# A change to a kernel

A Trainium2 kernel in raw Bass. Each change is traced through the code before it is run; then its result is given, and at the end why.

## The inputs

The reference program's inputs, by name, type and shape:

~~~text
x: float32 [8, 256, 128]
ctx_768: float32 [8, 1601, 96]
L0_attn_norm_w: float32 [128]
L0_attn_Wq: float32 [128, 128]
L0_attn_bq: float32 [128]
L0_attn_Wk: float32 [128, 128]
L0_attn_bk: float32 [128]
L0_attn_Wv: float32 [128, 128]
L0_attn_bv: float32 [128]
L0_attn_Wo: float32 [128, 128]
L0_attn_bo: float32 [128]
L0_xattn_Wq: float32 [128, 128]
L0_xattn_bq: float32 [128]
L0_xattn_Wkv: float32 [96, 256]
L0_xattn_bkv: float32 [256]
L0_xattn_Wo: float32 [128, 128]
L0_xattn_bo: float32 [128]
L0_ffn_positions: int32 [128]
L0_ffn_theta: float32 [32]
L0_ffn_gamma1: float32 [128]
L0_ffn_gamma2: float32 [128]
L0_ffn_q_w: float32 [128, 1024]
L0_ffn_q_b: float32 [1024]
L0_ffn_k_w: float32 [128, 1024]
L0_ffn_k_b: float32 [1024]
L0_ffn_v_w: float32 [128, 1024]
L0_ffn_v_b: float32 [1024]
L0_ffn_o_w: float32 [1024, 128]
L0_ffn_o_b: float32 [128]
L0_ffn_router_w: float32 [128, 31]
L0_ffn_router_b: float32 [31]
L0_ffn_sh_w1: float32 [128, 128]
L0_ffn_sh_b1: float32 [128]
L0_ffn_sh_w2: float32 [128, 128]
L0_ffn_sh_b2: float32 [128]
L0_ffn_re_w1: float32 [31, 128, 128]
L0_ffn_re_b1: float32 [31, 128]
L0_ffn_re_w2: float32 [31, 128, 128]
L0_ffn_re_b2: float32 [31, 128]
~~~

## The kernel

This version passes the check below. Parts that the changes do not touch are left out, as marked.

~~~python
import concourse.bass as bass
from concourse import mybir
from contextlib import ExitStack
F32 = mybir.dt.float32
BF16 = mybir.dt.bfloat16
ACT = mybir.ActivationFunctionType
ALU = mybir.AluOpType
AX = mybir.AxisListType
P = 128
B, T, D = 8, 256, 128
QT = T // P
H, HD = 16, D // 16
G, GH = 4, 4
SKV, DC = 1601, 96
MASKED = -1.0e30
PRODUCTS = [(0, 0), (0, 1), (0, 2), (1, 0), (1, 1), (2, 0)]
NP = len(PRODUCTS)
TWO_ONES = 1.0019378662109375
SHIFT_ROW = NP * HD
def build(nc, a, out):
    ctx = ExitStack()
    with ctx:
        def sb(name, shape, dt=F32):
            return ctx.enter_context(nc.sbuf_tensor(name, shape, dt))
        def sem(name):
            return ctx.enter_context(nc.semaphore(name))
        t = dict(
            x=sb("x_sb", [P, B * QT, D]),
            ident=sb("ident", [P, P]), identb=sb("identb", [P, P], BF16),
            mask_qk0=sb("mask_qk0", [P, 4, P], BF16), mask_qk1=sb("mask_qk1", [P, 2, 2 * P], BF16),
# ... lines 31 to 36 stand in the diff
                 msq=sb("msq", [P, QT]), rstd=sb("rstd", [P, QT]), xn=sb("xn", [P, QT, D]),
                 xr=sb("xr", [P, QT, D]), spare=sb("spare", [P, 1]))
        psum = ctx.enter_context(nc.psum_tensor("psum", [P, 8, 512], F32))
        own = SelfLoads(a, sb, sem)
        setup(nc, a, t, sem, own)
        tables = RotaryTables(nc, a, sb, sem)
        cross = CrossLoads(a, sb, sem)
        self_attention(nc, a, t, psum, s, tables, cross, own)
        tables.allocate_weights(sb, sem)
        cross_attention(nc, a, t, psum, s, cross, tables)
        t["an_cur"] = sb("an_cur", [P, QT, D])
        an_all = sb("an_all", [P, B * QT, D])
        experts_pre = ExpertLoads(a, sb, sem)
        rotary_attention(nc, a, t, psum, s, an_all, tables, experts_pre)
        d = dict(an=an_all, anT=sb("anT", [P, B * T]), gatesT=sb("gatesT", [32, B * T]), b1T=sb("b1T", [P, 32]), b2=experts_pre.b2,
                 gates=nc.dram_tensor("gates", [32, B * T], F32, kind="Internal").ap(), stored=sem("gates_stored"))
        gates_of_experts(nc, a, t, psum, d, experts_pre)
        experts(nc, a, t, psum, d, out, experts_pre)
def setup(nc, a, t, sem, own):
    with nc.Block() as block:
        x_loaded, cleared, idents = sem("x_loaded"), sem("cleared"), sem("idents")
        @block.sync
        def _(sp):
            sp.dma_start(t["x"][:], a["x"].rearrange("b (q p) d -> p (b q) d", p=P)).then_inc(x_loaded, 16)
            own.load(sp)
            sp.wait_ge(x_loaded, 16)
        @block.vector
        def _(dve):
            for name in ("ident", "identb", "mask_qk0", "mask_qk1", "mask_kq0", "mask_kq1"):
                nc.vector.memset(t[name][:], 0.0).then_inc(cleared, 1)
            nc.vector.memset(t["neg_half"][:], -0.5)
            nc.vector.memset(t["qst"].bitcast(F32)[:], 0.0)
            nc.vector.memset(t["kst"].bitcast(F32)[:, :, 0:T], TWO_ONES)
        @block.gpsimd
        def _(pool):
            pool.wait_ge(cleared, 6)
            for name in ("ident", "identb"):
# ... lines 74 to 81 left out
            nc.gpsimd.memset(t["kst"].bitcast(F32)[:, :, T:(SKV + 1) // 2], TWO_ONES)
# ... lines 83 to 89 left out
        ins = nc.vector.bn_aggr(s["mv"][:, q, :], s["stats"][:, q, :])
    link(ins)
    nc.vector.tensor_scalar_add(s["ve"][:], s["mv"][:, :, 1], eps).then_inc(var_ready, 1)
def layer_scale(nc, dve, link, x, s, rstd_ready, ready_at):
    dve.wait_ge(rstd_ready, ready_at)
    for q in range(QT):
        ins = nc.vector.tensor_scalar(s["xn"][:, q, :], x(q), s["mv"][:, q, 0:1], s["rstd"][:, q:q + 1],
                                      ALU.subtract, ALU.mult)
    link(ins)
def rms_stats(nc, link, s, eps, var_ready):
    for q in range(QT):
        link(nc.vector.bn_stats(s["stats"][:, q, :], s["xn"][:, q, :]))
    nc.vector.memset(s["spare"][:], 0.0)
    for q in range(QT):
        ins = nc.vector.bn_aggr(s["mv"][:, q, :], s["stats"][:, q, :])
    link(ins)
    link(nc.vector.tensor_tensor(s["msq"][:], s["mv"][:, :, 0], s["mv"][:, :, 0], ALU.mult))
    link(nc.vector.tensor_tensor(s["msq"][:], s["msq"][:], s["mv"][:, :, 1], ALU.add))
    nc.vector.tensor_scalar_add(s["ve"][:], s["msq"][:], eps).then_inc(var_ready, 1)
def rms_scale(nc, dve, link, s, weight, rstd_ready, ready_at):
    dve.wait_ge(rstd_ready, ready_at)
    for q in range(QT):
        ins = nc.vector.scalar_tensor_tensor(out=s["xr"][:, q, :], in0=s["xn"][:, q, :],
                                             scalar=s["rstd"][:, q:q + 1], in1=weight, op0=ALU.mult, op1=ALU.mult)
    link(ins)
def split3(nc, dve, link, parts, rest, src):
    link(nc.vector.tensor_copy(parts[0], src))
    link(nc.vector.tensor_tensor(rest, src, parts[0], ALU.subtract))
    link(nc.vector.tensor_copy(parts[1], rest))
    return nc.vector.tensor_tensor(parts[2], rest, parts[1], ALU.subtract)
def unit_heads(u):
    per, v = (4, u) if u < 4 else (2, u - 4)
    return [2 * k + v % 2 for k in range(per * (v // 2), per * (v // 2) + per)]
def column(h):
    return (h % 2) * (H // 2) + h // 2
def queries_of(qst, h, cols):
# ... lines 126 to 131 stand in the diff
        return stack[rows, slice(2 * tiles.start + i, 2 * tiles.stop, 2)]
    return stack[rows, tiles]
BOUNCES = 3
def bounce_parts(sp, scratch, parts, which, sem):
    n = parts.shape[2]
    if which == 0:
        copies = ((0, 3, parts[:, 0:1, :].to_broadcast([P, 3, n])), (3, 5, parts[:, 1:2, :].to_broadcast([P, 2, n])),
                  (5, 6, parts[:, 2:3, :]))
    else:
        copies = ((0, 3, parts), (3, 5, parts[:, 0:2, :]), (5, 6, parts[:, 0:1, :]))
    for lo, hi, src in copies:
        sp.dma_start(scratch[:, lo:hi, :], src).then_inc(sem, 16)
def load_stack(sp, stack, scratch, which, tiles, sem):
    n = scratch.shape[2]
    v = scratch.rearrange("(t i d) c n -> i (d c) t n", i=2, d=HD)
    for i in range(2):
        sp.dma_start(stack_rows(stack, which, i, 0, NP * HD, tiles)[:, :, 0:n], v[i, :, tiles]).then_inc(sem, 16)
CH, CD = 16, 64
UN = CH // 2
class RotaryTables:
    def __init__(self, nc, a, sb, sem):
        self.nc, self.a = nc, a
        self.w1, self.w2 = sb("c_w1", [P, 2, CH * CD]), sb("c_w2", [P, 2, CH * CD])
        self.tab = sb("c_tab", [P, 2, 2, T])
        self.bias, self.theta = sb("c_bias", [P, 2, 2, UN]), sb("c_theta", [P, 1])
        self.loaded, self.pos_set, self.own = sem("t_loaded"), sem("t_pos"), sem("t_own")
        self.reduced, self.made = sem("t_reduced"), sem("t_made")
    def allocate_weights(self, sb, sem):
        self.vw, self.ow = sb("c_vw", [D, CH * CD]), sb("c_ow", [P, UN, D])
        self.rows = sb("c_rows", [P, 3, D])
        self.vb = sb("c_vb", [P, CH * CD])
        self.w_loaded = sem("c_w_loaded")
    N_W = 6
    def load_weights(self, sp):
        a = self.a
        sp.dma_start(self.vw[:], a["L0_ffn_v_w"]).then_inc(self.w_loaded, 16)
        sp.dma_start(self.ow[:], a["L0_ffn_o_w"].rearrange("(j p) d -> p j d", p=P)).then_inc(self.w_loaded, 16)
        for n, name in enumerate(("gamma1", "gamma2", "o_b")):
            sp.dma_start(self.rows[:, n, :], a["L0_ffn_" + name].rearrange("(a d) -> a d", a=1).to_broadcast([P, D]))\
# ... lines 171 to 176 left out
    def load(self, sp):
# ... lines 178 to 180 left out
        with nc.allow_non_contiguous_dma(reason="biases are spread over partitions once"):
            for quarter in range(4):
                rows = slice(32 * quarter, 32 * quarter + 32)
                sp.dma_start(self.theta[rows, :], a["L0_ffn_theta"].rearrange("(p a) -> p a", a=1)).then_inc(self.loaded, 16)
                hh, par = quarter // 2, quarter % 2
                for m, name in enumerate(("q_b", "k_b")):
                    v = a["L0_ffn_" + name].rearrange("(j h f a) -> h a f j", j=UN, h=2, a=2)
                    for w in range(2):
                        sp.dma_start(self.bias[rows, m, w, :], v[hh, (par + w) % 2]).then_inc(self.loaded, 16)
# ... lines 190 to 192 left out
    def order_weights(self, pool):
        pool.wait_ge(self.loaded, 16 * self.N_LOADS)
        for m in range(2):
            v = self.raw[:, m, :].rearrange("p (g f a) -> p g a f", g=CH, a=2)
            for par in range(2):
                for dst, src in ((self.w1, par), (self.w2, 1 - par)):
                    self.nc.gpsimd.tensor_copy(dst[:, m, :].rearrange("p (g a f) -> p g a f", g=CH, a=2)[:, :, par], v[:, :, src])
# ... lines 200 to 234 left out
class SelfLoads:
    def __init__(self, a, sb, sem):
# ... lines 237 to 239 left out
        self.rows = sb("a_rows", [P, 3, D])
        self.w_loaded = sem("a_w_loaded")
    def load(self, sp):
        a = self.a
        for n, name in enumerate(("norm_w", "bv", "bo")):
            sp.dma_start(self.rows[:, n, :], a["L0_attn_" + name].rearrange("(a d) -> a d", a=1).to_broadcast([P, D]))\
# ... lines 246 to 250 left out
def self_attention(nc, a, t, psum, s, tables, cross, pre):
    ctx = ExitStack()
    with ctx:
        def sb(name, shape, dt=F32):
            return ctx.enter_context(nc.sbuf_tensor(name, shape, dt))
        def sem(name):
            return ctx.enter_context(nc.semaphore(name))
        w_nat, bqk, rows = pre.w_nat, pre.bqk, pre.rows
# ... lines 259 to 264 left out
        v_augs = [sb("a_v_aug%d" % j, [P, QT, H, 32]) for j in range(2)]
        mneg = sb("a_mneg", [P, QT, H])
        mparts = sb("a_mparts", [H, 2, T], BF16)
# ... lines 268 to 273 left out
        scratch = [[nc.dram_tensor("a_scratch%d%d" % (j, n), [P, NP, T], BF16, kind="Internal").ap() for n in range(2)]
                   for j in range(2)]
        ident, identb = t["ident"], t["identb"]
        qsts = [t["qst"], sb("a_q_stack1", [P, H, T], BF16)]
        ksts = [t["kst"][:, :, j * T:(j + 1) * T] for j in range(2)]
# ... lines 279 to 290 left out
        max_full, max_done = sem("a_max_full"), sem("a_max_done")
# ... lines 292 to 295 left out
        PER = {name: 2 * n for name, n in dict(
            item=3 + 1 + G + 2, norm=2, next=1, batch=1, stack=1, m=1, qk=1, unit=UNITS, scores=STEPS, values=STEPS, group=G,
# ... lines 298 to 311 left out
        def _(sp):
            T_ = Tally(PER)
            def bounce(j):
                sp.wait_ge(parts_ready, T_.up("next"))
                for which in range(2):
                    bounce_parts(sp, scratch[j][which], parts[:, :, which * T:which * T + T], which, bounced)
            def stack(j):
                sp.wait_ge(bounced, 2 * BOUNCES * 16 * T_.now("next"))
                for which, operand in enumerate((qsts[j], ksts[j])):
                    load_stack(sp, operand, scratch[j][which], which, slice(0, H // 2), stacked)
            def store_m(j):
                sp.wait_ge(m1_ready, T_.up("m"))
                for par in range(2):
                    for m in range(2):
                        sp.dma_start(stack_rows(qsts[j], 0, par, SHIFT_ROW + m, 1, slice(0, H // 2)), mparts[par * 8:par * 8 + 8, m, :])\
                            .then_inc(m_stacked, 16)
            def attend(b, j, more, further):
# ... lines 329 to 333 left out
                if further:
                    sp.wait_ge(st_full, T_.now("scores"))
                    sp.sem_inc(passed, 1)
                    stack(j)
            def begin():
                bounce(0)
                stack(0)
# ... lines 341 to 343 left out
                stack(1)
# ... lines 345 to 348 left out
        def _(pool):
# ... lines 350 to 355 left out
            def residual(b, j):
                pool.wait_ge(xr_ready, T_.up("next"))
                for q in range(QT):
                    nc.gpsimd.tensor_tensor(resid[:, j, q, :], s["xr"][:, q, :], rows[:, 2, :], ALU.add).then_inc(pool_own, 1)
# ... lines 360 to 378 left out
        def _(dve):
# ... lines 380 to 384 left out
            def norm(b, stage):
# ... lines 386 to 392 left out
                elif stage == 2:
                    rms_scale(nc, dve, own, s, rows[:, 0, :], rstd_ready, T_.up("norm"))
                    dve.sem_inc(xr_ready, 1)
            def item(kind, g=0):
# ... lines 397 to 401 left out
                elif kind == "m":
                    dve.wait_ge(m0_ready, T_.up("m"))
                    nc.vector.tensor_tensor(mparts[:, 1, :], prep[0:H, 0:T], mparts[:, 0, :], ALU.subtract)\
# ... lines 405 to 407 left out
                elif kind == "pv":
                    dve.wait_ge(prep_full, n)
                    o = prep[:, 0:2 * P].rearrange("p (q h c) -> p q h c", q=QT, h=GH)
                    own(nc.vector.reciprocal(rec[:], o[:, :, :, HD]))
                    nc.vector.tensor_tensor(
                        attn[:, :, 32 * g:32 * g + 32].rearrange("p q (h d) -> p q h d", h=GH), o[:, :, :, 0:HD],
                        rec[:].rearrange("p q (h a) -> p q h a", a=1).to_broadcast([P, QT, GH, HD]), ALU.mult)\
                        .then_inc(prep_free, 1)
                    if g == G - 1:
                        dve.wait_ge(prep_free, n)
                        for q in range(QT):
                            own(nc.vector.tensor_tensor(attn[:, q, :], attn[:, q, :], rows[:, 1, :], ALU.add))
# ... lines 420 to 432 left out
            def maxima(units):
                for u in units:
                    dve.wait_ge(max_full, T_.up("unit"))
# ... lines 436 to 464 left out
        def _(act):
# ... lines 466 to 468 left out
            def item(kind, j=0):
# ... lines 470 to 478 left out
                elif kind == "v":
                    act.wait_ge(prep_full, n)
                    nc.scalar.activation(v_augs[j][:, :, :, 0:HD],
                                         prep[:, 0:2 * D].rearrange("p (q h d) -> p q h d", q=QT, h=H), ACT.Copy)\
                        .then_inc(prep_free, 1)
                elif kind == "m":
                    act.wait_ge(prep_full, n)
                    nc.scalar.activation(mparts[:, 0, :], prep[0:H, 0:T], ACT.Copy).then_inc(m0_ready, 1)
# ... lines 487 to 501 left out
            def attend(b, j, more, further):
                for n in range(STEPS):
                    act.wait_ge(st_full, T_.up("scores"))
                    w = 2 * T if n % 2 == 0 else T
                    nc.scalar.activation(prob[:, n % 2, 0:2 * w].rearrange("p (a c) -> p a c", a=2),
                                         psum[:, 4 + 2 * (n % 2):6 + 2 * (n % 2), 0:w], ACT.Exp, scale=HD ** -0.5)\
# ... lines 508 to 520 left out
        def _(pe):
            T_ = Tally(PER)
            pe.wait_ge(w_loaded, 9 * 16)
            for n in range(4):
                last = nc.tensor.transpose(prep[:, n * D:(n + 1) * D], w_nat[:, n, :], ident[:])
            last.then_inc(wT_full, 1)
            pe.wait_ge(wT_free, 1)
            def item(kind):
                T_.up("item")
                wait(pe, prep_free, T_.now("item", 1))
                if kind == "x":
                    pe.wait_ge(xr_ready, T_.up("next"))
                    for q in range(QT):
                        last = nc.tensor.transpose(prep[:, q * P:(q + 1) * P], s["xr"][:, q, :], ident[:])
# ... lines 535 to 541 left out
                elif kind == "m":
                    pe.wait_ge(max_done, T_.now("unit"))
                    for q in range(QT):
                        last = nc.tensor.transpose(prep[0:H, q * P:(q + 1) * P], mneg[:, q, :], ident[:])
                elif kind == "pv":
                    pe.wait_ge(pv_copied, T_.up("group"))
                    for q in range(QT):
                        last = nc.tensor.transpose(prep[:, q * P:(q + 1) * P], pvs[:, q * P:(q + 1) * P], ident[:])
                elif kind == "attnT":
                    pe.wait_ge(attn_ready, T_.now("batch"))
                    for q in range(QT):
                        last = nc.tensor.transpose(prep[:, q * P:(q + 1) * P], attn[:, q, :], ident[:])
# ... lines 554 to 558 left out
            def scores_t(n, j):
# ... lines 560 to 564 left out
                for par in range(2):
                    nc.tensor.matmul(psum[:, 4 + 2 * (n % 2) + par, 0:2 * w], identb[:],
                                     t["mask_kq%d" % kt][:].rearrange("p h q -> p (h q)"), start=True, stop=False)
                for hh in range(GH):
                    h = g * GH + hh
                    dst = psum[:, 4 + 2 * (n % 2) + hh % 2, (hh // 2) * w:(hh // 2) * w + w]
                    last = nc.tensor.matmul(dst, keys_of(ksts[j], h, slice(kt * P, kt * P + P)),
                                            queries_of(qsts[j], h, slice(kt * P, T)), start=False, stop=(hh >= 2))
                last.then_inc(st_full, 1)
            def values(n, j):
# ... lines 575 to 579 left out
                for hh in range(GH):
                    c = (hh % 2) * 2 * w + (hh // 2) * w
                    last = nc.tensor.matmul(pv[32 * hh:32 * hh + 32, kt * P:T], v_augs[j][:, kt, g * GH + hh, :],
                                            prob[:, n % 2, c:c + w], start=(kt == 0), stop=(kt == 1),
                                            tile_position=(0, 32 * hh))
                last.then_inc(pv_done, 1)
            def maxima(units, j):
                for u in units:
                    if u == 0:
                        pe.wait_ge(stacked, T_.up("stack") * 4 * 16)
# ... lines 590 to 594 left out
                    for n, h in enumerate(heads):
                        last = nc.tensor.matmul(bank[:, n * keys:(n + 1) * keys], queries_of(qsts[j], h, slice(q * P, q * P + P)),
                                                keys_of(ksts[j], h, slice(0, keys)), start=False, stop=(n == len(heads) - 1))
                    last.then_inc(max_full, 1)
# ... lines 599 to 642 left out
CHUNKS = [(c * SKV // 4, (c + 1) * SKV // 4) for c in range(4)]
CW = max(e - s for s, e in CHUNKS)
UNITS_B = QT * GH * 4
M_STEP = 9
# ... lines 647 to 649 left out
def units_of_step(n):
    head = HEAD
    if n < M_STEP:
        lo, k = UNITS_B - head, M_STEP
        return [lo + u for u in range(n * head // k, (n + 1) * head // k)]
# ... lines 655 to 675 left out
class CrossLoads:
    def __init__(self, a, sb, sem):
# ... lines 678 to 681 left out
        self.rows = sb("b_rows", [P, 2, D])
# ... lines 683 to 685 left out
    def load(self, sp):
        a = self.a
        for dst, src in ((self.wq[:], a["L0_xattn_Wq"]), (self.wo[:], a["L0_xattn_Wo"]), (self.wkv[:], a["L0_xattn_Wkv"]),
                         (self.bq[:], a["L0_xattn_bq"].rearrange("(p a) -> p a", a=1)),
                         (self.bk[:], a["L0_xattn_bkv"][0:D].rearrange("(p a) -> p a", a=1)),
                         (self.rows[:, 0, :], a["L0_xattn_bkv"][D:2 * D].rearrange("(a d) -> a d", a=1).to_broadcast([P, D])),
                         (self.rows[:, 1, :], a["L0_xattn_bo"].rearrange("(a d) -> a d", a=1).to_broadcast([P, D]))):
            sp.dma_start(dst, src).then_inc(self.w_loaded, 16)
        self.load_ctx(sp, a["ctx_768"][0])
    def load_ctx(self, sp, src):
        sp.dma_start(self.ctx_sb[:, 0:KT - 1, :], src[0:(KT - 1) * P].rearrange("(k p) d -> p k d", p=P)).then_inc(self.ctx_loaded, 16)
        sp.dma_start(self.ctx_sb[0:tile_rows(KT - 1), KT - 1, :], src[(KT - 1) * P:SKV]).then_inc(self.ctx_loaded, 16)
def cross_attention(nc, a, t, psum, s, pre, tables):
    ctx = ExitStack()
    with ctx:
        def sb(name, shape, dt=F32):
            return ctx.enter_context(nc.sbuf_tensor(name, shape, dt))
        def sem(name):
            return ctx.enter_context(nc.semaphore(name))
        wq, wo, wkv, bq, bk, rows, ctx_sb = pre.wq, pre.wo, pre.wkv, pre.bq, pre.bk, pre.rows, pre.ctx_sb
        resid = sb("b_resid", [P, QT, D])
        xT = sb("b_xT", [P, T])
        qf, qrest = sb("b_qf", [P, T]), sb("b_qrest", [P, T])
        qparts = sb("b_qparts", [P, 3, T], BF16)
        ctxT = sb("b_ctxT", [DC, SKV])
        kf, krest = sb("b_kf", [P, 2, CW]), sb("b_krest", [P, 2, CW])
        zeros = sb("b_zeros", [P, CW])
        kparts = sb("b_kparts", [P, 3, SKV], BF16)
        v_new = sb("b_v_new", [P, KT, D])
        v_aug = sb("b_v_aug", [P, KT, H, 32])
        chunk_max = sb("b_chunk_max", [P, 2, QT, GH, 4])
        mneg = sb("b_mneg", [P, QT, GH])
        mparts = sb("b_mparts", [GH, 2, T], BF16)
        prob = sb("b_prob", [P, 2, GH * T])
        pvs = sb("b_pvs", [P, T])
        rec = sb("b_rec", [P, QT, GH])
        attn = sb("b_attn", [P, QT, D])
# ... lines 723 to 729 stand in the diff
        var_ready, rstd_ready, xn_ready = sem("b_var_ready"), sem("b_rstd_ready"), sem("b_xn_ready")
        dve_own, pool_own = sem("b_dve_own"), sem("b_pool_own")
        prep_full, prep_free = sem("b_prep_full"), sem("b_prep_free")
        ctx_loaded, ctx_used = pre.ctx_loaded, sem("b_ctx_used")
        kf_ready, k_split = sem("b_kf_ready"), sem("b_k_split")
        qf_ready, q_split = sem("b_qf_ready"), sem("b_q_split")
        q_bounced, k_bounced, stacked = sem("b_q_bounced"), sem("b_k_bounced"), sem("b_stacked")
        v_evacuated, v_placed = sem("b_v_evacuated"), sem("b_v_placed")
        max_full, max_done, mneg_ready = sem("b_max_full"), sem("b_max_done"), sem("b_mneg_ready")
        m0_ready, m1_ready, m_stacked = sem("b_m0_ready"), sem("b_m1_ready"), sem("b_m_stacked")
        st_full, exp_done, pv_done, pv_copied = sem("b_st_full"), sem("b_exp_done"), sem("b_pv_done"), sem("b_pv_copied")
        attn_ready, resid_ready, x_done = sem("b_attn_ready"), sem("b_resid_ready"), sem("b_x_done")
        passed = sem("b_passed")
        PER = dict(item=len(PREP_AT), step=4 * KT, unit=4 * UNITS_B, group=4, batch=1, kchunk=4, half=2,
                   stacked=8 * 16, m_stacked=4 * 64, dma=BOUNCES * 16, kdma=BOUNCES * 16, ctx=32, own_dve=NORM_LINKS + G + 2,
                   own_pool=4 * 2 + 2, mneg=4, vchunk=4, placed=2, out=1)
        N_W = pre.N_W
        block = ctx.enter_context(nc.Block())
        def parts_of_program(eng, tally, prologue, part):
            prologue()
            part(-1, 3, first=True, last=False)
            with eng.Fori(0, B - 2) as i:
                tally.enter(i)
                for r in range(4):
                    part(i, r, first=False, last=False)
                tally.leave(B - 2)
            for r in range(4):
                part(B - 2, r, first=False, last=False)
            for r in range(3):
                part(B - 1, r, first=False, last=True)
        @block.sync
        def _(sp):
            T_ = Tally(PER)
            def load_ctx(b):
                wait(sp, ctx_used, T_.now("batch"))
                sp.sem_inc(passed, 1)
                src = a["ctx_768"][b] if isinstance(b, int) else a["ctx_768"][bass.ds(b, 1)].rearrange("a s d -> (a s) d")
                pre.load_ctx(sp, src)
            def bounce():
                wait(sp, stacked, T_.now("stacked"))
                sp.sem_inc(passed, 1)
                sp.wait_ge(k_split, T_.up("kchunk", 4))
                bounce_parts(sp, k_scr, kparts[:], 1, k_bounced)
                sp.wait_ge(q_split, T_.up("batch"))
                bounce_parts(sp, q_scr, qparts[:], 0, q_bounced)
# ... lines 775 to 781 stand in the diff
                    load_operand(which, half, stacked)
            def store_m(g):
# ... lines 784 to 790 stand in the diff
                bounce_parts(sp, q_scr, qparts[:], 0, q_bounced)
                sp.wait_ge(q_bounced, T_.up("dma", BOUNCES * 16))
                load_operand(0, 0, half_stacked)
                for c, (lo, hi) in enumerate(CHUNKS):
                    sp.wait_ge(k_split, T_.up("kchunk"))
                    bounce_parts(sp, k_scr[:, :, lo:hi], kparts[:, :, lo:hi], 1, k_bounced if c == 3 else chunks_bounced)
                load_operand(0, 1, stacked)
                sp.wait_ge(chunks_bounced, 3 * BOUNCES * 16)
                sp.wait_ge(k_bounced, T_.now("dma"))
                load_operand(1, 0, half_stacked)
                load_operand(1, 1, stacked)
                T_.up("stacked", 4 * 16)
                tables.load_weights(sp)
                store_m(0)
            def part(i, r, first, last):
                if r == 3:
                    if not first:
                        sp.wait_ge(st_full, T_.now("step"))
                        load_half(1)
                    if not isinstance(i, int) or i + 2 < B:
                        load_ctx(i + 2)
                if prep_item(r, M_STEP, first, last):
                    store_m(PREP_AT[(r, M_STEP)][1])
                T_.up("step", KT)
                if r == 0 and not last:
                    bounce()
                    sp.wait_ge(st_full, T_.now("step"))
                    load_half(0)
            parts_of_program(sp, T_, prologue, part)
        @block.gpsimd
        def _(pool):
            T_ = Tally(PER)
            def own(ins):
                ins.then_inc(pool_own, 1)
                pool.wait_ge(pool_own, T_.up("own_pool"))
            def power():
                pool.wait_ge(var_ready, T_.up("batch"))
                nc.gpsimd.tensor_tensor(s["rstd"][:], s["ve"][:], t["neg_half"][:], ALU.pow).then_inc(rstd_ready, 1)
            def split_k():
                wait(pool, k_bounced, T_.now("dma"))
                for c, (lo, hi) in enumerate(CHUNKS):
                    n = T_.up("kchunk")
                    pool.wait_ge(kf_ready, n)
                    own(nc.gpsimd.tensor_tensor(krest[:, c % 2, 0:hi - lo], kf[:, c % 2, 0:hi - lo], kparts[:, 0, lo:hi], ALU.subtract))
                    own(nc.gpsimd.tensor_tensor(kparts[:, 1, lo:hi], krest[:, c % 2, 0:hi - lo], zeros[:, 0:hi - lo], ALU.add))
                    nc.gpsimd.tensor_tensor(kparts[:, 2, lo:hi], krest[:, c % 2, 0:hi - lo], kparts[:, 1, lo:hi], ALU.subtract)\
# ... lines 837 to 844 left out
            def place_v(half):
# ... lines 846 to 848 left out
                c = half * H // 2
                for lo, hi, n in ((0, KT - 1, P), (KT - 1, KT, tile_rows(KT - 1))):
                    ins = nc.gpsimd.tensor_copy(v_aug[0:n, lo:hi, c:c + H // 2, 0:HD],
                                                v_new[0:n, lo:hi, c * HD:(c + H // 2) * HD].rearrange("p k (h d) -> p k h d", h=H // 2))
                ins.then_inc(v_placed, 1)
            def residual(b):
                wait(pool, x_done, T_.now("out"))
                T_.up("out")
                for q in range(QT):
                    ins = nc.gpsimd.tensor_tensor(
                        resid[:, q, :], t["x"][:, bass.ds(b * QT + q, 1), :].rearrange("p a d -> p (a d)"), rows[:, 1, :], ALU.add)
# ... lines 860 to 885 left out
        def _(dve):
# ... lines 887 to 898 left out
            def unit(u):
                v = T_.up("unit")
                q, c, hh = u // (4 * GH), u // GH % 4, u % GH
                half = (T_.n["unit"] - 1) // UNITS_B % 2
                w = CHUNKS[c][1] - CHUNKS[c][0]
                dve.wait_ge(max_full, v)
                nc.vector.tensor_reduce(out=chunk_max[:, half, q, column4(hh), c:c + 1], in_=psum[:, 2 + u % 2, 0:w],
                                        axis=AX.X, op=ALU.max).then_inc(max_done, 1)
                if u == UNITS_B - 1:
                    dve.wait_ge(max_done, T_.now("unit"))
                    nc.vector.tensor_reduce(out=mneg[:], in_=chunk_max[:, half], axis=AX.X, op=ALU.max, negate=True)\
                        .then_inc(mneg_ready, 1)
            def item(kind, g, b):
                n = T_.up("item")
                if kind == "m":
                    dve.wait_ge(m0_ready, T_.up("group"))
                    nc.vector.tensor_tensor(mparts[:, 1, :], prep[0:GH, 0:T], mparts[:, 0, :], ALU.subtract)\
# ... lines 916 to 918 left out
                elif kind == "pv":
                    dve.wait_ge(prep_full, n)
                    o = prep[:, 0:2 * P].rearrange("p (q h c) -> p q h c", q=QT, h=GH)
                    own(nc.vector.reciprocal(rec[:], o[:, :, :, HD]))
                    nc.vector.tensor_tensor(
                        attn[:, :, 32 * g:32 * g + 32].rearrange("p q (h d) -> p q h d", h=GH), o[:, :, :, 0:HD],
                        rec[:].rearrange("p q (h a) -> p q h a", a=1).to_broadcast([P, QT, GH, HD]), ALU.mult)\
                        .then_inc(prep_free, 1)
                    if g == G - 1:
                        dve.wait_ge(prep_free, n)
                        own(nc.vector.tensor_tensor(attn[:, 0, :], attn[:, 0, :], rows[:, 0, :], ALU.add))
                        own(nc.vector.tensor_tensor(attn[:, 1, :], attn[:, 1, :], rows[:, 0, :], ALU.add))
# ... lines 931 to 971 left out
        def _(act):
            T_ = Tally(PER)
            def item(kind, g):
# ... lines 975 to 978 left out
                if kind == "ctx":
                    cols = min(4 * P, SKV - 4 * P * g)
                    nc.scalar.activation(ctxT[:, 4 * P * g:4 * P * g + cols], prep[0:DC, 0:cols], ACT.Copy).then_inc(prep_free, 1)
                elif kind == "k":
                    lo, hi = CHUNKS[g]
# ... lines 984 to 988 left out
                    nc.scalar.activation(kf[:, g % 2, 0:hi - lo], prep[:, 0:hi - lo], ACT.Identity, bias=bk[:])
                    nc.scalar.activation(kparts[:, 0, lo:hi], prep[:, 0:hi - lo], ACT.Identity, bias=bk[:]).then_inc(kf_ready, 1)
# ... lines 991 to 1002 left out
                elif kind == "v":
                    wait(act, v_placed, T_.now("half"))
                    if g == 3:
                        T_.up("half", 2)
# ... lines 1007 to 1013 left out
                elif kind == "m":
                    nc.scalar.activation(mparts[:, 0, :], prep[0:GH, 0:T], ACT.Copy).then_inc(m0_ready, 1)
# ... lines 1016 to 1024 left out
            def part(i, r, first, last):
                for n in range(KT):
# ... lines 1027 to 1030 left out
                    nc.scalar.activation(prob[0:k, buf, :].rearrange("p (a c) -> p a c", a=2),
                                         psum[0:k, 4 + 2 * buf:6 + 2 * buf, :], ACT.Exp, scale=HD ** -0.5)\
# ... lines 1033 to 1045 left out
        def _(pe):
            T_ = Tally(PER)
            pending = []
            def item(kind, g):
                n = T_.up("item")
                wait(pe, prep_free, T_.now("item", 1))
                if kind == "ctx":
                    if g == 0:
                        pe.wait_ge(ctx_loaded, T_.up("ctx", 32))
                    for j, kt in enumerate(range(4 * g, min(4 * g + 4, KT))):
                        k = tile_rows(kt)
                        last = nc.tensor.transpose(prep[0:DC, j * P:j * P + k], ctx_sb[0:k, kt, :], ident[0:k, 0:k])
# ... lines 1058 to 1061 left out
                elif kind == "k":
                    lo, hi = CHUNKS[g]
                    nc.tensor.matmul(prep[:, 0:hi - lo], wkv[:, 0:D], ctxT[:, lo:hi], start=True, stop=True).then_inc(prep_full, 1)
                elif kind == "x":
                    pe.wait_ge(xn_ready, T_.up("batch"))
                    for q in range(QT):
                        last = nc.tensor.transpose(prep[:, q * P:(q + 1) * P], s["xn"][:, q, :], ident[:])
                    last.then_inc(prep_full, 1)
                elif kind == "q":
                    nc.tensor.matmul(prep[:, 0:T], wq[:], xT[:], start=True, stop=True).then_inc(prep_full, 1)
                elif kind == "v":
                    for j, kt in enumerate(range(4 * g, min(4 * g + 4, KT))):
                        k = tile_rows(kt)
                        last = nc.tensor.matmul(prep[0:k, j * D:(j + 1) * D], ctxT[:, kt * P:kt * P + k], wkv[:, D:2 * D],
                                                start=True, stop=True)
                    last.then_inc(prep_full, 1)
                elif kind == "m":
                    pe.wait_ge(mneg_ready, T_.up("mneg"))
                    for q in range(QT):
                        last = nc.tensor.transpose(prep[0:GH, q * P:(q + 1) * P], mneg[:, q, :], ident[:])
                    last.then_inc(prep_full, 1)
                elif kind == "pv":
                    pe.wait_ge(pv_copied, T_.up("group"))
                    for q in range(QT):
                        last = nc.tensor.transpose(prep[:, q * P:(q + 1) * P], pvs[:, q * P:(q + 1) * P], ident[:])
                    last.then_inc(prep_full, 1)
                elif kind == "attnT":
                    pe.wait_ge(attn_ready, T_.up("out"))
                    for q in range(QT):
                        last = nc.tensor.transpose(prep[:, q * P:(q + 1) * P], attn[:, q, :], ident[:])
                    last.then_inc(prep_full, 1)
                elif kind == "out":
                    for q in range(QT):
                        last = nc.tensor.matmul(prep[:, q * D:(q + 1) * D], attnT[:, q * P:(q + 1) * P], wo[:],
                                                start=True, stop=True)
                    last.then_inc(prep_full, 1)
            def unit(g, u):
                T_.up("unit")
                wait(pe, max_done, T_.now("unit", 2))
# ... lines 1101 to 1108 stand in the diff
                k = tile_rows(kt)
                for hh in range(GH):
                    c = (hh % 2) * 2 * T + (hh // 2) * T
                    last = nc.tensor.matmul(pv[32 * hh:32 * hh + 32, :], v_aug[0:k, kt, g * GH + hh, :],
                                            prob[0:k, buf, c:c + T], start=(kt == 0), stop=(kt == KT - 1),
                                            tile_position=(0, 32 * hh))
                last.then_inc(pv_done, 1)
            def prologue():
                pe.wait_ge(w_loaded, N_W * 16)
                for it in PROLOGUE_ITEMS[:-1]:
                    item(*it)
                pe.wait_ge(half_stacked, 4 * 16)
                for u in range(UNITS_B):
                    unit(0, u)
                item(*PROLOGUE_ITEMS[-1])
                for u in range(UNITS_B - HEAD):
                    unit(1, u)
            def part(i, r, first, last):
                g = (r + 1) % 4
                for n in range(KT):
                    T_.up("step")
                    if n == 0:
                        pe.wait_ge(m_stacked, T_.up("m_stacked", 64))
                    wait(pe, exp_done, T_.now("step", 2))
                    k, buf = tile_rows(n), (T_.n["step"] - 1) % 2
# ... lines 1134 to 1141 stand in the diff
                        unit_group = (g + 1) % 4 if n < M_STEP else (g + 2) % 4
                        if u == 0 and unit_group % 2 == 0:
                            pe.wait_ge(stacked, T_.up("stacked", 4 * 16))
                        unit(unit_group, u)
                    if n == 1 and not first:
                        pe.wait_ge(pv_copied, T_.now("group", -1))
                    if n == 1 and r == 3:
                        pe.wait_ge(v_placed, T_.up("placed", 2 if first else 1))
                    if n == 1 and r == 1:
                        pe.wait_ge(v_placed, T_.now("placed"))
                    for u in units[1:2]:
                        unit(unit_group, u)
                    it = prep_item(r, n, first, last)
                    if it:
                        item(*it)
                    if pending:
                        values()
                    pending.append((g, n, buf, 1))
                    for u in units[2:]:
                        unit(unit_group, u)
                if r == 3 and not first:
                    T_.up("placed")
            parts_of_program(pe, T_, prologue, part)
            pending[0] = pending[0][:3] + (0,)
            values()
            for it in (("pv", 3), ("attnT", 0), ("out", 0)):
                item(*it)
C_ITEMS = {0: [("c", 1)], 1: [("v", 0)], 2: [("c", 2), ("v", 1)], 4: [("c", 3), ("v", 2)],
           5: [("o", 0), ("v", 3)], 6: [("c", 0)]}
C_PREV = (("c", 1), ("c", 2), ("c", 3), ("o", 0))
SCORES_LAG, TURN_LAG, VALUES_LAG = 2, 3, 4
def c_items(slot, first, drain):
    return [it for it in C_ITEMS.get(slot, []) if not (first and it in C_PREV) and not (drain and it not in C_PREV)]
def c_unit(slot, lag, first, drain):
    n = slot - lag
    if (n < 0 and first) or (n >= 0 and drain):
        return None
    return n % UN
def rotary_attention(nc, a, t, psum, s, an_all, tables, experts_pre):
    ctx = ExitStack()
    with ctx:
        def sb(name, shape, dt=F32):
            return ctx.enter_context(nc.sbuf_tensor(name, shape, dt))
# ... lines 1185 to 1187 left out
        vw, ow, rows, vb, w_loaded = tables.vw, tables.ow, tables.rows, tables.vb, tables.w_loaded
# ... lines 1189 to 1237 left out
        def _(pool):
# ... lines 1239 to 1243 left out
            def norm(b, stage):
# ... lines 1245 to 1252 left out
                for q in range(QT):
                    ins = nc.gpsimd.tensor_tensor(an_all[:, bass.ds(b * QT + q, 1), :].rearrange("p a d -> p (a d)"),
                                                  s["xr"][:, q, :], rows[:, 2, :], ALU.add)
                ins.then_inc(resid_ready, 1)
            def slot(i, n, first, drain, ahead):
# ... lines 1258 to 1261 left out
                if u is not None:
                    pool.wait_ge(terms_ready, T_.up("unit"))
                    par = u % 2
                    for hh in range(2):
                        r = slice(64 * hh, 64 * hh + 64)
                        nc.gpsimd.tensor_tensor(qz[r, 2 * u + hh, :], turned[r, par, 0, 0, :], turned[r, par, 0, 1, :], ALU.add)\
                            .then_inc(own_pool, 1)
                        pool.wait_ge(own_pool, T_.up("own_pool"))
                    nc.gpsimd.tensor_tensor(kT[:, u, :], turned[:, par, 1, 0, :], turned[:, par, 1, 1, :], ALU.add)\
# ... lines 1271 to 1274 left out
        def _(dve):
# ... lines 1276 to 1280 left out
            def item(kind, g, b):
                n = T_.up("item")
                if kind == "v":
                    dve.wait_ge(item_full, n)
                    q, half = g % 2, g // 2
                    w = CH * CD // 2
                    nc.vector.tensor_tensor(v_aug[:, q, 8 * half:8 * half + 8, 0:CD], misc.rearrange("p (h d) -> p h d", h=8),
                                            vb[:, half * w:half * w + w].rearrange("p (h d) -> p h d", h=8), ALU.add)\
# ... lines 1289 to 1298 left out
            def finish(b):
                rms_scale(nc, dve, own, s2, rows[:, 1, :], rstd_ready, T_.up("norm"))
# ... lines 1301 to 1304 left out
            def norm(b, stage):
# ... lines 1306 to 1312 left out
                else:
                    rms_scale(nc, dve, own, s, rows[:, 0, :], rstd_ready, T_.up("norm"))
# ... lines 1315 to 1317 left out
            def slot(i, n, first, drain, ahead):
                u = c_unit(n, SCORES_LAG, first, drain)
                if u is not None:
                    dve.wait_ge(s_full, T_.up("scores"))
                    par = u % 2
                    nc.vector.tensor_reduce(out=mneg[:, par, 0, :], in_=s0_bank[:, 0:2 * P].rearrange("p (h k) -> p h k", h=2),
                                            axis=AX.X, op=ALU.max, negate=True)
                    nc.vector.tensor_reduce(out=mneg[:, par, 1, :], in_=s1_bank.rearrange("p (h k) -> p h k", h=2),
# ... lines 1326 to 1355 left out
        def _(act):
# ... lines 1357 to 1366 left out
            def slot(i, n, first, drain, ahead):
# ... lines 1368 to 1370 left out
                if u is not None:
                    act.wait_ge(m_ready, T_.up("scores"))
                    wait(act, tp_full, T_.now("scores", 2))
                    par = u % 2
                    for hh in range(2):
                        nc.scalar.activation(prob[:, par, hh, 0:P], s0_bank[:, hh * P:(hh + 1) * P], ACT.Exp,
                                             bias=mneg[:, par, 0, hh:hh + 1])
                        ins = nc.scalar.activation(prob[:, par, hh, P:3 * P], s1_bank[:, hh * 2 * P:(hh + 1) * 2 * P], ACT.Exp,
                                                   bias=mneg[:, par, 1, hh:hh + 1])
# ... lines 1380 to 1387 left out
        def _(pe):
            T_ = Tally(PER)
            pe.wait_ge(w_loaded, N_W * 16)
            def item(kind, g):
                T_.up("item")
                wait(pe, item_free, T_.now("item", 1))
                if kind == "x":
                    pe.wait_ge(xr_ready, T_.up("batch"))
                    for q in range(QT):
                        last = nc.tensor.transpose(misc[:, q * P:(q + 1) * P], s["xr"][:, q, :], t["ident"][:])
                elif kind == "v":
                    q, half = g % 2, g // 2
# ... lines 1400 to 1402 left out
                    last = nc.tensor.matmul(misc, xT[:, q * P:(q + 1) * P], vw[:, half * w:half * w + w], start=True, stop=True)
                elif kind == "c":
                    for j in range(2):
                        for q in range(QT):
                            last = nc.tensor.transpose(misc[:, (j * QT + q) * P:(j * QT + q + 1) * P],
                                                       att[:, q, (2 * g + j) * P:(2 * g + j + 1) * P], t["ident"][:])
# ... lines 1409 to 1416 left out
            def slot(i, n, first, drain, ahead):
# ... lines 1418 to 1438 left out
                if u is not None:
                    pe.wait_ge(exp_done, T_.up("turn"))
                    wait(pe, probT_ready, T_.now("turn", 1))
                    for hh in range(2):
                        for k in range(3):
                            last = nc.tensor.transpose(psum[:, 4 + hh, k * P:(k + 1) * P], prob[:, u % 2, hh, k * P:(k + 1) * P],
                                                       t["ident"][:])
# ... lines 1446 to 1476 left out
TW = B * T // WCH
# ... lines 1478 to 1502 left out
def gates_of_experts(nc, a, t, psum, d, pre):
    ctx = ExitStack()
    with ctx:
        def sb(name, shape, dt=F32):
            return ctx.enter_context(nc.sbuf_tensor(name, shape, dt))
# ... lines 1508 to 1524 left out
        def _(sp):
            for c in range(WCH):
                cols = slice(c * TW, (c + 1) * TW)
                sp.wait_ge(gates_copied, c + 1)
                sp.dma_start(d["gates"][:, cols], d["gatesT"][:, cols]).then_inc(d["stored"], 16)
# ... lines 1530 to 1574 left out
        def _(pe):
            per = NT // WCH
            for c in range(WCH):
                for k in range(per):
                    ins = nc.tensor.transpose(psum[:, c, k * P:(k + 1) * P], d["an"][:, c * per + k, :], t["ident"][:])
                ins.then_inc(turned, 1)
            pe.wait_ge(loaded, N_W * 16)
            nc.tensor.transpose(psum[:, 5, 0:32], b1[:], t["ident"][0:32, 0:32]).then_inc(turned, 1)
# ... lines 1583 to 1589 left out
            for c in range(WCH):
                for k in range(c * per, (c + 1) * per):
                    cols = slice((k % per) * P, (k % per + 1) * P)
                    ins = nc.tensor.transpose(psum[0:32, c, cols], gates[:, k, :], t["ident"][:])
                ins.then_inc(gates_turned, 1)
def experts(nc, a, t, psum, d, out, pre):
    ctx = ExitStack()
    with ctx:
        def sb(name, shape, dt=F32):
            return ctx.enter_context(nc.sbuf_tensor(name, shape, dt))
# ... lines 1600 to 1626 left out
        def _(sp):
# ... lines 1628 to 1631 left out
            load_row(slice(NE, NE + 1), 0)
            load_row(slice(0, 1), 1)
# ... lines 1634 to 1694 left out
        def _(pe):
# ... lines 1696 to 1721 left out
            for c in range(WCH):
                pe.wait_ge(y_copied, c + 1)
                for q in range(4):
                    ins = nc.tensor.transpose(psum[:, 4 + c, q * P:(q + 1) * P], yT[:, c, q * P:(q + 1) * P], t["ident"][:])
# ... lines 1726 to 1747 left out
~~~

## The check

Each version is built for the chip and then run in the instruction-level simulator with its race detector on. The run must end, and the outputs must be finite and agree with the reference within bounds. A version can fail by a data race, a semaphore race, a deadlock, NaN or inf, wrong values, a read of memory that it has not written, or a refusal by the build. The simulator fills memory that was never written with NaN and refuses most reads of bytes that still belong to an earlier tile. The race detector takes semaphore waits and drains, with what follows from them, as order. Queue order serves between TensorE's matmuls and transposes, except in the row-tile case below; on another engine it does not order a compute instruction's write after an earlier compute instruction's read, whatever the distance. It also counts as data races, when nothing orders them, two engines on one PSUM bank and 32-partition quadrant, reads included; two matmuls from different row tiles of one tiling mode into one bank and quadrant; and two Pool instructions in which different Q7 cores both read or both write the same 16 partitions, the cores being counted from each operand's start partition. A wait on an engine's compute instruction covers its earlier compute instructions. Most reads of SBUF or PSUM bytes last written under another tensor's name are refused, padding included.

## Change 1, to the kernel above

~~~diff
--- before.py
+++ after.py
@@ -31,6 +31,7 @@
             mask_kq0=sb("mask_kq0", [P, 2, 2 * P], BF16), mask_kq1=sb("mask_kq1", [P, 2, P], BF16),
             neg_half=sb("neg_half", [P, QT]),
             qst=sb("q_stack", [P, H, T], BF16),
+            qd=sb("q_dense", [P, H // 2, T], BF16),
             kst=sb("k_stack", [P, H // 2, SKV + 1], BF16),
         )
         s = dict(stats=sb("stats", [P, QT, 6]), mv=sb("mv", [P, QT, 2]), ve=sb("ve", [P, QT]),
@@ -126,6 +127,8 @@
     return qst[:, h, cols]
 def keys_of(kst, h, cols):
     return kst[:, h // 2, cols]
+def half_of(stack, h, cols, rows=NP * HD + 2):
+    return stack[64 * (h % 2):64 * (h % 2) + rows, h // 2, cols]
 def stack_rows(stack, which, i, row, count, tiles):
     rows = slice(64 * i + row, 64 * i + row + count)
     if which == 0:
@@ -723,7 +726,7 @@
         attnT = sb("b_attnT", [P, T])
         q_scr = nc.dram_tensor("b_q_scratch", [P, NP, T], BF16, kind="Internal").ap()
         k_scr = nc.dram_tensor("b_k_scratch", [P, NP, SKV], BF16, kind="Internal").ap()
-        qst, kst, ident = t["qst"], t["kst"], t["ident"]
+        qst, kst, ident = t["qd"], t["kst"], t["ident"]
         prep, pv = psum[:, 0, :], psum[:, 1, 0:T]
         w_loaded, ones_set, half_stacked = pre.w_loaded, sem("b_ones_set"), sem("b_half_stacked")
         chunks_bounced = sem("b_chunks_bounced")
@@ -775,7 +778,7 @@
                 sp.wait_ge(q_bounced, T_.up("dma", BOUNCES * 16))
                 sp.wait_ge(k_bounced, T_.now("dma"))
             def load_operand(which, half, done):
-                load_stack(sp, (qst, kst)[which], (q_scr, k_scr)[which], which, slice(4 * half, 4 * half + 4), done)
+                load_stack(sp, (qst, kst)[which], (q_scr, k_scr)[which], 1, slice(4 * half, 4 * half + 4), done)
             def load_half(half):
                 T_.up("stacked", 4 * 16)
                 for which in range(2):
@@ -784,7 +787,7 @@
                 sp.wait_ge(m1_ready, T_.up("group"))
                 for par in range(2):
                     for m in range(2):
-                        sp.dma_start(stack_rows(qst, 0, par, SHIFT_ROW + m, 1, slice(2 * g, 2 * g + 2)), mparts[2 * par:2 * par + 2, m, :])\
+                        sp.dma_start(stack_rows(qst, 1, par, SHIFT_ROW + m, 1, slice(2 * g, 2 * g + 2)), mparts[2 * par:2 * par + 2, m, :])\
                             .then_inc(m_stacked, 16)
             def prologue():
                 sp.wait_ge(q_split, T_.up("batch"))
@@ -1101,8 +1104,9 @@
                 q, c, hh = u // (4 * GH), u // GH % 4, u % GH
                 lo, hi = CHUNKS[c]
                 h = g * GH + hh
-                nc.tensor.matmul(psum[:, 2 + u % 2, 0:hi - lo], queries_of(qst, h, slice(q * P, q * P + P)),
-                                 keys_of(kst, h, slice(lo, hi)), start=True, stop=True).then_inc(max_full, 1)
+                nc.tensor.matmul(psum[:, 2 + u % 2, 0:hi - lo], half_of(qst, h, slice(q * P, q * P + P), NP * HD),
+                                 half_of(kst, h, slice(lo, hi), NP * HD), start=True, stop=True,
+                                 tile_position=(64 * (h % 2), 0)).then_inc(max_full, 1)
             def values():
                 g, kt, buf, back = pending.pop()
                 pe.wait_ge(exp_done, T_.now("step", back))
@@ -1134,8 +1138,9 @@
                     for hh in range(GH):
                         h = g * GH + hh
                         lastmm = nc.tensor.matmul(psum[0:k, 4 + 2 * buf + hh % 2, (hh // 2) * T:(hh // 2) * T + T],
-                                                  keys_of(kst, h, slice(n * P, n * P + k)),
-                                                  queries_of(qst, h, slice(0, T)), start=True, stop=True)
+                                                  half_of(kst, h, slice(n * P, n * P + k)),
+                                                  half_of(qst, h, slice(0, T)), start=True, stop=True,
+                                                  tile_position=(64 * (h % 2), 0))
                     lastmm.then_inc(st_full, 1)
                     units = units_of_step(n) if units_left(r, n, last) else []
                     for u in units[:1]:
~~~

### Trace

1. Hunks in order.
- Hunk 1 adds `qd` "q_dense" [128, 8, 256] bf16, 4096 bytes per partition, live for the whole kernel.
- Hunk 2 adds `half_of`: partitions 64*(h%2) onward, default NP*HD+2 rows, tile h//2.
- Hunk 3 makes `qst` inside cross_attention mean `t["qd"]`.
- Hunk 4 makes `load_operand` use layout 1 for queries too.
- Hunk 5 makes `store_m` use layout 1.
- Hunk 6 gives the unit matmuls (banks 2 and 3) 48 rows and a row tile.
- Hunk 7 gives the score matmuls (banks 4 to 7) 50 rows and a row tile.
No semaphore count is edited.

2. Numbers. D=128, HD=8, NP=6, so NP*HD=48, SHIFT_ROW=48 and the default row count is 50. CHUNKS are about 400 wide, KT=13 and the last tile has 65 rows. `half_of` covers partitions 0..49 or 64..113, so each fits a 64-row half.

3. Hunk 1, space. The visible tensors during cross attention come to roughly 51 KiB permanent (with `kst` at 25,632 bytes), about 34 KiB of rotary tables and weights, 12 KiB of self and cross loads, and 75,550 bytes of cross-attention buffers. That is near 170 KiB, against about 208 KiB usable. The rotary and expert phases keep `an_all` and unseen ExpertLoads buffers; those declarations are left out, so their total cannot be formed. Growth is 4 KiB. This stays a small open risk.

4. Hunk 4, does the DMA destination match its source? `stack_rows(stack, 1, i, 0, 48, tiles)` gives `stack[rows, tiles]`, with rows 64i..64i+47. For half 0 the tiles are 0..3 and the shape is [48, 4, 256]. The source is `v[i, :, tiles]` from "(t i d) c n -> i (d c) t n", which is [48, 4, 256]. Head 2t+i lands in tile t, half i. `half_of` reads head h at tile h//2, half h%2, the same place. Head 5: tile 2, rows 64..111, on both sides. Half 1 uses tiles 4..7, and `qd` has exactly 8. Does the new layout argument also alter the bounce? No: `bounce_parts(sp, q_scr, qparts[:], 0, q_bounced)` still has 0, so query parts keep the order 0,0,0,1,1,2 against the key parts 0,1,2,0,1,0. The products stay paired.

5. Hunk 5. Destination for g=3, par=1, m=0: row 64+48=112, tiles 6..7, shape [1, 2, 256]. The source is `mparts[2:4, 0, :]`, 512 elements. The old strided form also named two slots. `column4`'s body is not printed; the old destination for par=1 was heads 4g+1 and 4g+3, and the new one is tiles 2g and 2g+1 in half 1, the same heads in the same order. Four DMAs of 16 make 64, matching `T_.up("m_stacked", 64)`.

6. Who writes every byte of `qd` before its first read? Prologue: `load_operand(0, 0, half_stacked)` and `load_operand(1, 0, half_stacked)` are two DMAs each, 64 in all, and PE does `pe.wait_ge(half_stacked, 4 * 16)`. Units of groups 0 and 1 then read tiles 0..3, rows 0..47 and 64..111, all landed. The shift rows are unwritten then, but `half_of(qst, ..., NP * HD)` stops before them. Scores of group 0 read 50 rows, after the m_stacked wait. Groups 2 and 3 units begin after `pe.wait_ge(stacked, ...)` when `unit_group % 2 == 0`. Rows 50..63 and 114..127 hold NaN but no operand includes them. No zero fill is needed, since the other head's half is no longer in the contraction.

7. Keys. Rows 48, 49, 112 and 113 of `kst` must be 1. Setup writes F32 columns 0..255 on DVE and 256..800 on Pool with TWO_ONES, whose bits are two bf16 ones. That covers bf16 columns 0..1601. Loads write only 48 rows per half, so these rows stay ones. Scores are q·k plus the two shift parts.

8. Does dropping the shift rows from the units change the result? Before, the maximum included whatever shift the rows held from the previous batch. Now the maximum is of q·k alone, and the scores then add its negative. Softmax does not depend on the shift, and exp now gets an argument at or below about zero. Values stay finite and the denominator contains a term near 1.

9. Hunk 6, row tiles and banks. The danger is two row tiles of one mode in one bank and quadrant. The bank is 2 + u%2, hh = u%4, h = 4g+hh. u=0: bank 2, row tile 0. u=1: bank 3, row tile 64. u=2: bank 2, row tile 0. u=15: hh=3, bank 3, row 64. u=31: bank 3, row 64; the next group's u=0 is bank 2, row 0. GH is even and 4g is even, so bank 2 only ever sees row tile 0 and bank 3 only row tile 64, however `units_of_step` cuts the list.

10. Hunk 7. The bank is 4 + 2*buf + hh%2. buf=0: heads hh=0,2 in bank 4 from row 0, hh=1,3 in bank 5 from row 64. buf=1: banks 6 and 7 alike. Parity of h equals parity of hh, so no bank mixes row tiles. Within a bank the two matmuls use columns 0..255 and 256..511, each with start=True and stop=True, so clearing the bits loses no sum.

11. Other matmuls. Prep uses bank 0, with contractions of 65, 96 or 128 rows. Values use bank 1 with `tile_position=(0, 32 * hh)` and 128 or 65 rows. Neither shares a bank with the tiled matmuls. Self attention's banks are separated by its finished block.

12. Operand legality. Contractions of 48 and 50 rows start at 0 or 64 and need a 64-row tile, for which 64 is a legal row position. It equals the operands' start partition, as the Trainium skill's TensorE page asks. Output starts at partition 0 with column position 0, and M is 128 or 65. Both operands are bf16 from SBUF starting on the same partition, and N is at most 401. A unit writes at most 401 fp32, under a bank.

13. Does one increment still cover the two row tiles? `lastmm.then_inc(st_full, 1)` sits on hh=3, row 64, while hh=2 ran on row 0. The TensorE page says concurrent matmuls complete in program order and that one increment on the last tile's matmul is sound; the check's wait rule agrees. ACT therefore reads both banks safely, and `exp_done` and `max_done` still guard the rewriting.

14. Overwrites of `qd`. `load_half(0)` follows the st_full wait for the end of r=0, group 1's scores; units then are on groups 2 and 3. Tiles 0..3 are free. `load_half(1)` at r=3 waits for the end of r=2, group 3's scores; tiles 4..7 are free until the stacked wait. For `store_m(g)`, m1_ready follows the PE "m" transpose, which follows the previous batch's group g scores; units no longer read those rows. In the merged tiles, par 0 and par 1 hold different partitions, so the DMAs do not overlap.

15. Weighing. The riskiest new access is the pair of row tiles at 0 and 64 writing PSUM. It is closed by `2 + u % 2` and `4 + 2 * buf + hh % 2` having the same parity as `64 * (h % 2)`. Unwritten rows are closed by the 48-row and 50-row limits. What remains is the unseen space total of the later phases. The forecast is that the version will pass.

Verdict before the run: it passes the check (chance of passing: 86 in 100).

### Result

The version passed the check. It also gave the right result on a Trainium2 chip.

## Why change 1 passed

A near version read memory that it had not written, or went out of bounds:

~~~text
RuntimeError: Attempt to read data for sbuf tensor q_dense (id: 15) accessed memory that's partially uninitialized
~~~

From that version to this one:

~~~diff
--- before.py
+++ after.py
@@ -128,7 +128,6 @@
 def keys_of(kst, h, cols):
     return kst[:, h // 2, cols]
-SR = NP * HD + 2
-def half_of(stack, h, cols):
-    return stack[64 * (h % 2):64 * (h % 2) + SR, h // 2, cols]
+def half_of(stack, h, cols, rows=NP * HD + 2):
+    return stack[64 * (h % 2):64 * (h % 2) + rows, h // 2, cols]
 def stack_rows(stack, which, i, row, count, tiles):
     rows = slice(64 * i + row, 64 * i + row + count)
@@ -1106,6 +1105,6 @@
                 lo, hi = CHUNKS[c]
                 h = g * GH + hh
-                nc.tensor.matmul(psum[:, 2 + u % 2, 0:hi - lo], half_of(qst, h, slice(q * P, q * P + P)),
-                                 half_of(kst, h, slice(lo, hi)), start=True, stop=True,
+                nc.tensor.matmul(psum[:, 2 + u % 2, 0:hi - lo], half_of(qst, h, slice(q * P, q * P + P), NP * HD),
+                                 half_of(kst, h, slice(lo, hi), NP * HD), start=True, stop=True,
                                  tile_position=(64 * (h % 2), 0)).then_inc(max_full, 1)
             def values():
~~~

The easiest break is the first read of `q_dense`. The passing kernel's `q_stack` is zeroed by `nc.vector.memset(t["qst"].bitcast(F32)[:], 0.0)`. The new tensor has no memset. `load_stack` writes 48 rows per 64-partition half (NP*HD = 6*8), and only `store_m` writes the two shift rows from `SHIFT_ROW` = 48 on.

In the prologue PE waits `half_stacked` for 64 and runs all 32 units of group 0. The `m` item that yields group 0's shift comes after them, so rows 48, 49, 112 and 113 are still unwritten. `half_of(qst, h, slice(q * P, q * P + P), NP * HD)` ends at row 47 or 111, so each unit reads loaded bytes only. Scores take 50 rows, but only after the `m_stacked` wait.

The near version's `half_of` took `SR` = 50 rows for units as well, and stopped on `q_dense` as "partially uninitialized". The message names the tensor, not the instruction; the lines that differ change only the rows that the unit matmul reads, so it is the reader. The rule on unwritten reads comes from the check.

Leaving the shift out of the maximum is sound: softmax is unchanged by a common shift, and the scores then add minus the plain maximum.

The units' two row tiles stay apart too: `2 + u % 2` has the parity of `h`, which picks the row tile `64 * (h % 2)`, since 4g is even. The no-sharing rule is the skill's PSUM page's.

The trace in hindsight. The forecast was right. Step 6 decided it: group 0's units run before the shift rows exist and stop short of them. The near version's message bears this out. Step 9 rightly closed the row tiles of the units by parity.

Step 8 is false for batch 0: "whatever the shift rows held from the previous batch". There the passing kernel's rows held what self attention's `store_m` had put in the same `q_stack`. Its conclusion stands. Step 15 words the parity wrongly: `64 * (h % 2)` is always even, and it is `h` whose parity the bank shares, as steps 9 and 10 work out.

The result settles step 3's open space total, part of which rested on left-out declarations: the build fitted the added 4096 bytes. The order of heads in step 5, left open through the unprinted `column4`, is not settled by right values, since softmax is unchanged by a common shift.

To carry over. When an operand moves from a zero-filled tensor to a new one without a memset, check for each reader that its row range is already written at its first trip, above all where one reader runs before the rows that a later store supplies.
